# A change to a kernel

A Trainium2 kernel in raw Bass. Each change is traced through the code before it is run; then its result is given, and at the end why.

## The inputs

The reference program's inputs, by name, type and shape:

~~~text
x: float32 [625, 512]
src: int32 [10000]
dst: int32 [10000]
L0_gnn_W: float32 [512, 512]
L0_gnn_b_w: float32 [512]
L0_gnn_a: float32 [1024]
L0_gnn_b_a: float32 []
L0_ffn_rw: float32 [7, 512]
L0_ffn_rb: float32 [7]
L0_ffn_w1: float32 [8, 512, 2048]
L0_ffn_b1: float32 [8, 2048]
L0_ffn_w2: float32 [8, 2048, 512]
L0_ffn_b2: float32 [8, 512]
~~~

## The kernel

This version passes the check below. Parts that the changes do not touch are left out, as marked.

~~~python
from contextlib import ExitStack
import concourse.bass as bass
from concourse import mybir
ALU = mybir.AluOpType
ACT = mybir.ActivationFunctionType
F32 = mybir.dt.float32
F32R = mybir.dt.float32r
F16 = mybir.dt.float16
I32 = mybir.dt.int32
P = 128
N = 625
TB = 125
NB = N // TB
D = 512
DK = D // P
E = 8
HID = 2048
HT = HID // P
CW = 512
CH = HID // CW
TC = CW // P
NP = N + 1
HALVES = ((0, 314), (314, 312))
UNITS = 2 * HT
PIECES = DK + TC
EPS = 1e-5
SLOPE = 0.2
FLT_MAX = 3.4028234663852886e38
EDGES = 10000
EC = EDGES // TB
LO_N = 313
OW = 314
# ... lines 33 to 42 stand in the diff
            return scope.enter_context(nc.sbuf_tensor(name, shape, dt))
        def sem(name):
            return ctx.enter_context(nc.semaphore(name))
        y_ps = ctx.enter_context(nc.psum_tensor("y_ps", [P, NB, 512], F32))
        r_ps = ctx.enter_context(nc.psum_tensor("r_ps", [P, 3, 512], F32))
        acc = sb(ctx, "acc", [TB, NB, D])
        xn = sb(ctx, "xn", [TB, NB, D])
        xt_hi = sb(ctx, "xt_hi", [P, DK, NP], F32R)
        xt_lo = sb(ctx, "xt_lo", [P, DK, NP], F32R)
        ident = sb(ctx, "ident", [P, P])
        stats = sb(ctx, "stats", [TB, NB, 6])
        moments = sb(ctx, "moments", [TB, NB, 2])
        var_eps = sb(ctx, "var_eps", [TB, NB])
        minus_half = sb(ctx, "minus_half", [TB, NB])
        rstd = sb(ctx, "rstd", [TB, NB])
        leaf = sb(ctx, "leaf", [TB, NB, E])
        rwt = sb(ctx, "rwt", [P, DK, 8])
        rwt_hi = sb(ctx, "rwt_hi", [P, DK, 8], F32R)
        rwt_lo = sb(ctx, "rwt_lo", [P, DK, 8], F32R)
        rb_bc = sb(ctx, "rb_bc", [TB, 7])
        logits = sb(ctx, "logits", [TB, NB, 7])
        e_neg = sb(ctx, "e_neg", [TB, NB, 7])
        prob = sb(ctx, "prob", [TB, NB, 7, 2])
# ... lines 66 to 78 stand in the diff
            scratch = sb(gnn, "scratch", [TB, D])
            a_bc = sb(gnn, "a_bc", [TB, 2, D])
            bw_bc = sb(gnn, "bw_bc", [TB, D])
            ba_bc = sb(gnn, "ba_bc", [TB, 1])
            s_dst = sb(gnn, "s_dst", [TB, NB])
# ... lines 84 to 101 stand in the diff
                wg_hi = sb(early, "wg_hi", [P, DK, D], F32R)
# ... lines 103 to 120 stand in the diff
        x_in = sem("x_in")
        edges_in = sem("edges_in")
# ... lines 123 to 128 stand in the diff
        consts_ready = sem("consts_ready")
        iota_ready = sem("iota_ready")
        dve_seq = sem("dve_seq")
        ve_ready = sem("ve_ready")
        rstd_ready = sem("rstd_ready")
        xn_ready = sem("xn_ready")
        tp_done = sem("tp_done")
        xt_hi_ready = sem("xt_hi_ready")
        xt_ready = sem("xt_ready")
        wg_hi_ready = sem("wg_hi_ready")
        wg_ready = sem("wg_ready")
        hg_done = sem("hg_done")
        h32_ready = sem("h32_ready")
        hg_hi_ready = sem("hg_hi_ready")
        hg_ready = sem("hg_ready")
        oh_ready = sem("oh_ready")
# ... lines 145 to 151 stand in the diff
        ex_max = sem("ex_max")
        ex_ready = sem("ex_ready")
        attn_ready = sem("attn_ready")
        attn_hi_ready = sem("attn_hi_ready")
        attn_lo_ready = sem("attn_lo_ready")
        agg_done = sem("agg_done")
        den_done = sem("den_done")
        den_read = sem("den_read")
        rt_hi_ready = sem("rt_hi_ready")
        rt_ready = sem("rt_ready")
        router_done = sem("router_done")
        logits_ready = sem("logits_ready")
        e_neg_ready = sem("e_neg_ready")
        w_hi_ready = sem("w_hi_ready")
        w_ready = sem("w_ready")
        b1_ready = sem("b1_ready")
        h_done = sem("h_done")
        gelu_done = sem("gelu_done")
        h_hi_ready = sem("h_hi_ready")
        h_ready = sem("h_ready")
        l2_done = sem("l2_done")
        y_done = sem("y_done")
        y_added = sem("y_added")
        b2_added = sem("b2_added")
        w1_v = w1.rearrange("e (k p) n -> e p k n", p=P)
        w2_v = w2.rearrange("e (t p) n -> e p t n", p=P)
        block = ctx.enter_context(nc.Block())
        @block.sync
        def _(sp):
# ... lines 181 to 187 stand in the diff
            sp.dma_start(ba_bc[:], b_a.partition_broadcast(TB)).then_inc(vec_in, 16)
            def load_chunk(e, c):
                slot = c % 2
                sp.dma_start(w_raw[slot][:, 0:DK, :], w1_v[bass.ds(e, 1), :, :, c * CW:(c + 1) * CW]
# ... lines 192 to 208 stand in the diff
            with sp.Fori(1, E) as e:
                for c in range(CH):
                    sp.wait_ge(w_ready, e * (CH * PIECES) + PIECES * (c - 1))
                    load_chunk(e, c)
            for b in range(NB):
                sp.wait_ge(y_added, NB * E + b + 1)
                sp.dma_start(out[b * TB:(b + 1) * TB, :], acc[:, b, :]).then_inc(out_written, 16)
# ... lines 216 to 239 stand in the diff
                                   ALU.pow).then_inc(rstd_ready, 1)
        @block.scalar
        def _(act):
            act.wait_ge(wg_in, 16)
            for k in range(DK):
                act.activation(wg_hi[:, k, :], wg_raw[:, k, :], ACT.Copy).then_inc(wg_hi_ready, 1)
            def transposed_hi(first):
                for b in range(NB):
                    act.wait_ge(tp_done, first + b + 1)
                    act.activation(xt_hi[:, :, b * TB:(b + 1) * TB],
                                   r_ps[:, TP_BANK[first + b], 0:DK * TB].rearrange("p (k n) -> p k n", k=DK),
                                   ACT.Copy).then_inc(xt_hi_ready, 1)
            def counts_to_int(gr):
                for jb in range(NB):
# ... lines 254 to 290 stand in the diff
            def expert(e, last):
                act.wait_ge(b1_ready, e + 1)
                for c in range(CH):
                    for t in range(TC):
                        j = TC * c + t
                        for hf, (n0, nw) in enumerate(HALVES):
                            u = 2 * j + hf
                            act.wait_ge(h_done, e * UNITS + u + 1)
                            if j >= 2:
                                act.wait_ge(h_ready, e * UNITS + u - 3)
                            act.activation(g[:, j % 2, n0:n0 + nw], r_ps[:, u % 3, 0:nw], ACT.Gelu,
                                           bias=b1_now[:, j:j + 1]).then_inc(gelu_done, 1)
                        if last and c == CH - 1:
                            continue
                        for m in (2 * t, 2 * t + 1):
# ... lines 306 to 308 left out
                            if c == CH - 1 and m == PIECES - 1:
                                act.wait_ge(gelu_done, e * UNITS + UNITS)
                            act.activation(w_hi[s][:, m, :], w_raw[s][:, m, :], ACT.Copy).then_inc(w_hi_ready, 1)
                if not last:
                    act.activation(b1_now[:], b1_sb[:, bass.ds(e * HT + HT, HT)], ACT.Copy).then_inc(b1_ready, 1)
            act.activation(b1_now[:], b1_sb[:, 0:HT], ACT.Copy).then_inc(b1_ready, 1)
            with act.Fori(0, E - 1) as e:
                expert(e, False)
            expert(E - 1, True)
        @block.vector
        def _(dve):
            seq = [0]
            def landed():
                seq[0] += 1
                return seq[0]
            def layernorm_stats(b):
                dve.bn_stats(stats[:, b, :], acc[:, b, :]).then_inc(dve_seq, 1)
                dve.wait_ge(dve_seq, landed())
                dve.bn_aggr(moments[:, b, :], stats[:, b, :]).then_inc(dve_seq, 1)
                dve.wait_ge(dve_seq, landed())
            def layernorm_apply(b):
                dve.tensor_scalar(xn[:, b, :], acc[:, b, :], moments[:, b, 0:1], rstd[:, b:b + 1],
                                  ALU.subtract, ALU.mult).then_inc(xn_ready, 1)
            def transposed_lo(i):
                b = i % NB
                dve.wait_ge(xt_hi_ready, i + 1)
                dve.tensor_tensor(xt_lo[:, :, b * TB:(b + 1) * TB],
# ... lines 336 to 374 stand in the diff
            dve.tensor_scalar(upper[:], edge_f[:, 1, :], float(LO_N), None, ALU.is_ge).then_inc(dve_seq, 1)
            dve.wait_ge(dve_seq, landed())
            dve.scalar_tensor_tensor(dst_lo[:], upper[:], -float(LO_N), edge_f[:, 1, :], ALU.mult,
                                     ALU.add).then_inc(dve_seq, 1)
            landed()
# ... lines 380 to 454 stand in the diff
                    dve.wait_ge(agg_done, b + 1)
                    dve.scalar_tensor_tensor(acc[:, b, :], y_ps[0:TB, b, :], rden[:, b:b + 1], acc[:, b, :],
                                             ALU.mult, ALU.add).then_inc(y_added, 1)
                    dve.wait_ge(y_added, b + 1)
                    layernorm_stats(b)
                    dve.tensor_scalar(var_eps[:, b:b + 1], moments[:, b, 1:2], EPS, None, ALU.add).then_inc(ve_ready, 1)
                if b >= 1:
                    dve.wait_ge(rstd_ready, 1 + b)
                    layernorm_apply(b - 1)
            for b in range(NB):
                transposed_lo(NB + b)
            dve.wait_ge(router_done, 1)
            for b in range(NB):
                i = dve.tensor_tensor(logits[:, b, :], r_ps[0:TB, 1, 8 * b:8 * b + 7], rb_bc[:], ALU.add)
            i.then_inc(logits_ready, 1)
            dve.wait_ge(e_neg_ready, 1)
            dve.tensor_scalar(e_neg[:], e_neg[:], 1.0, None, ALU.add).then_inc(dve_seq, 1)
            dve.wait_ge(dve_seq, landed())
            dve.reciprocal(prob[:, :, :, 1], e_neg[:]).then_inc(dve_seq, 1)
            dve.wait_ge(dve_seq, landed())
            dve.tensor_scalar(prob[:, :, :, 0], prob[:, :, :, 1], -1.0, 1.0, ALU.mult, ALU.add).then_inc(dve_seq, 1)
            dve.wait_ge(dve_seq, landed())
            for m in range(4):
                dve.tensor_tensor(pair[:, :, m], prob[:, :, 0, m // 2], prob[:, :, 1 + m // 2, m % 2],
                                  ALU.mult).then_inc(dve_seq, 1)
                landed()
            dve.wait_ge(dve_seq, seq[0])
            for n in range(E):
                dve.tensor_tensor(leaf[:, :, n], pair[:, :, n // 2], prob[:, :, 3 + n // 2, n % 2],
                                  ALU.mult).then_inc(dve_seq, 1)
                landed()
            dve.wait_ge(dve_seq, seq[0])
            def expert(e, last):
                for c in range(CH):
                    for t in range(TC):
                        j = TC * c + t
                        for hf, (n0, nw) in enumerate(HALVES):
                            u = 2 * j + hf
                            cols = slice(n0, n0 + nw)
                            dve.wait_ge(gelu_done, e * UNITS + u + 1)
                            if hf == 0 and j >= 2:
                                dve.wait_ge(l2_done, e * (HT - 1) + j - 1)
                            dve.tensor_copy(h_hi[:, j % 2, cols], g[:, j % 2, cols]).then_inc(h_hi_ready, 1)
                            dve.wait_ge(h_hi_ready, e * UNITS + u + 1)
                            dve.tensor_tensor(h_lo[:, j % 2, cols], g[:, j % 2, cols],
                                              h_hi[:, j % 2, cols].bitcast(F32), ALU.subtract).then_inc(h_ready, 1)
# ... lines 501 to 506 stand in the diff
                                                     ALU.mult, ALU.add).then_inc(b2_added, 1)
                        if last and c == CH - 1:
                            continue
                        for m in (2 * t, 2 * t + 1):
                            s = (c + 1) % 2
                            dve.wait_ge(w_hi_ready, e * (CH * PIECES) + PIECES * (c + 1) + m + 1)
                            dve.tensor_tensor(w_lo[s][:, m, :], w_raw[s][:, m, :], w_hi[s][:, m, :].bitcast(F32),
                                              ALU.subtract).then_inc(w_ready, 1)
                dve.wait_ge(b2_added, e * NB + NB)
                for b in range(NB):
                    dve.wait_ge(y_done, e * NB + b + 1)
                    dve.scalar_tensor_tensor(acc[:, b, :], y_ps[0:TB, b, :], leaf[:, b, bass.ds(e, 1)], acc[:, b, :],
                                             ALU.mult, ALU.add).then_inc(y_added, 1)
            with dve.Fori(0, E - 1) as e:
                expert(e, False)
            expert(E - 1, True)
        @block.tensor
        def _(pe):
            def product(out_ap, lhs, rhs, start, stop):
                pe.matmul(out_ap, lhs[0], rhs[0], start=start, stop=False)
                pe.matmul(out_ap, lhs[0], rhs[1], start=False, stop=False)
                return pe.matmul(out_ap, lhs[1], rhs[0], start=False, stop=stop)
            def transpose_block(i):
                b = i % NB
                pe.wait_ge(xn_ready, i + 1)
                for k in range(DK):
# ... lines 533 to 563 stand in the diff
                    pe.wait_ge(h32_ready, b - 2)
                for k in range(DK):
                    cols = slice(b * TB, (b + 1) * TB)
# ... lines 567 to 634 stand in the diff
                        cols = slice(n0, n0 + nw)
                        wc = slice(t * P, (t + 1) * P)
                        m = product(r_ps[:, u % 3, 0:nw], (w_hi[s][:, k, wc], w_lo[s][:, k, wc]),
                                    (xt_hi[:, k, cols], xt_lo[:, k, cols]), k == 0, k == DK - 1)
                    m.then_inc(h_done, 1)
            def output(e, j):
                s, t = (j // TC) % 2, j % TC
                pe.wait_ge(w_ready, e * (CH * PIECES) + PIECES * (j // TC) + DK + t + 1)
                pe.wait_ge(h_ready, e * UNITS + 2 * j + 2)
                if j == 0:
                    pe.wait_ge(y_added, e * NB + NB)
                for b in range(NB):
                    cols = slice(b * TB, (b + 1) * TB)
                    m = product(y_ps[0:TB, b, :], (h_hi[:, j % 2, cols], h_lo[:, j % 2, cols]),
                                (w_hi[s][:, DK + t, :], w_lo[s][:, DK + t, :]), j == 0, j == HT - 1)
                    if j == HT - 1:
                        m.then_inc(y_done, 1)
                if j < HT - 1:
                    m.then_inc(l2_done, 1)
            with pe.Fori(0, E) as e:
                hidden(e, 0)
                for j in range(1, HT):
# ... lines 657 to 664 stand in the diff
    import concourse.bacc as bacc
    from concourse.bass_utils import run_bass_kernel_spmd
    rw = np.asarray(L0_ffn_rw)
    rw_t = rw.reshape(rw.shape[0], DK, P).transpose(2, 1, 0).reshape(P, -1)
    b1_t = np.asarray(L0_ffn_b1).reshape(E * HT, P).T
    ins = {
        "x": x, "src": src, "dst": dst, "w_gnn": L0_gnn_W, "b_w": L0_gnn_b_w, "a_vec": L0_gnn_a,
        "b_a": np.asarray(L0_gnn_b_a).reshape(1), "rw_t": rw_t, "rb": L0_ffn_rb, "w1": L0_ffn_w1, "b1_t": b1_t,
        "w2": L0_ffn_w2, "b2": L0_ffn_b2,
    }
    nc = bacc.Bacc("TRN2", target_bir_lowering=False, num_devices=1)
    arrays, args = {}, {}
    for name, value in ins.items():
# ... lines 678 to 680 left out
    args["out"] = nc.dram_tensor("out_x", (N, D), F32, kind="ExternalOutput").ap()
# ... lines 682 to 684 left out
~~~

## The check

Each version is built for the chip and then run in the instruction-level simulator with its race detector on. The run must end, and the outputs must be finite and agree with the reference within bounds. A version can fail by a data race, a semaphore race, a deadlock, NaN or inf, wrong values, a read of memory that it has not written, or a refusal by the build. The simulator fills memory that was never written with NaN and refuses most reads of bytes that still belong to an earlier tile.

## Change 1, to the kernel above

~~~diff
--- before.py
+++ after.py
@@ -33,10 +33,11 @@
 SW = 626
 FIELD = 4096.0
 FIELD_BITS = 12
-OH_SLOTS = 4
-GROUPS = (28, 28, 24)
-CONSTS = 7
-assert sum(GROUPS) == EC and max(GROUPS) * TB < FIELD and all(g % OH_SLOTS == 0 for g in GROUPS)
+STEP = 4
+OH_SLOTS = 8
+GROUPS = (7, 7, 6)
+CONSTS = 8
+assert sum(GROUPS) * STEP == EC and max(GROUPS) * STEP * TB < FIELD and OH_SLOTS % STEP == 0
 def gnn_ffn_kernel(nc, x, src, dst, w_gnn, b_w, a_vec, b_a, rw_t, rb, w1, b1_t, w2, b2, out):
     with ExitStack() as ctx:
         def sb(scope, name, shape, dt=F32):
@@ -66,13 +67,12 @@
         pair = sb(ctx, "pair", [TB, NB, 4])
         b1_sb = sb(ctx, "b1_sb", [P, E * HT])
         b1_now = sb(ctx, "b1_now", [P, HT])
-        b2_bc = sb(ctx, "b2_bc", [TB, E, D])
         w_raw = [sb(ctx, "w_raw0", [P, PIECES, CW])]
         w_hi = [sb(ctx, "w_hi0", [P, PIECES, CW], F32R)]
         w_lo = [sb(ctx, "w_lo0", [P, PIECES, CW], F32R)]
         with ExitStack() as gnn:
-            wg_raw = sb(gnn, "wg_raw", [P, DK, D])
-            count = sb(gnn, "count", [TB, NB, N])
+            wg_raw = w_raw[0][:, 0:DK, :]
+            count = sb(gnn, "count", [TB, NB, 2, OW], I32)
             hg_hi = sb(gnn, "hg_hi", [TB, NB, D], F32R)
             hg_lo = sb(gnn, "hg_lo", [TB, NB, D], F32R)
             h32 = sb(gnn, "h32", [TB, 2, D])
@@ -84,18 +84,19 @@
             s_src = sb(gnn, "s_src", [TB, NB])
             s_src_b = sb(gnn, "s_src_b", [TB, NB])
             s_src_s = sb(gnn, "s_src_s", [TB, NB])
+            s_bc = sb(gnn, "s_bc", [TB, NP])
+            diag = sb(gnn, "diag", [TB, NB, TB])
+            ex_lin = sb(gnn, "ex_lin", [TB, NB, NP])
+            ex_sl = sb(gnn, "ex_sl", [TB, 2, NP])
             ones_f = sb(gnn, "ones_f", [TB, TB])
-            ones_2 = sb(gnn, "ones_2", [TB, 2], F32)
             ones_r = sb(gnn, "ones_r", [TB, 2], F32R)
             iota_src = sb(gnn, "iota_src", [TB, SW], F16)
-            iota_i = sb(gnn, "iota_i", [TB, SW], I32)
             edge_i = sb(gnn, "edge_i", [TB, 2, EC], I32)
             edge_f = sb(gnn, "edge_f", [TB, 2, EC])
             upper = sb(gnn, "upper", [TB, EC])
             dst_lo = sb(gnn, "dst_lo", [TB, EC])
             dst_val = sb(gnn, "dst_val", [TB, EC])
             den = sb(gnn, "den", [TB, NB])
-            den_zero = sb(gnn, "den_zero", [TB, NB])
             den_safe = sb(gnn, "den_safe", [TB, NB])
             rden = sb(gnn, "rden", [TB, NB])
             with ExitStack() as early:
@@ -103,18 +104,15 @@
                 wg_lo = sb(early, "wg_lo", [P, DK, D], F32R)
                 oh_src = sb(early, "oh_src", [TB, OH_SLOTS, SW], F16)
                 oh_dst = sb(early, "oh_dst", [TB, OH_SLOTS, OW], F16)
-                packed = sb(early, "packed", [TB, NB, OW], I32)
-                cnt_up = sb(early, "cnt_up", [TB, NB, OW], I32)
-                cnt_dn = sb(early, "cnt_dn", [TB, NB, OW], I32)
             with ExitStack() as late:
-                attn_hi = sb(late, "attn_hi", [TB, NB, N], F32R)
-                attn_lo = sb(late, "attn_lo", [TB, NB, N], F32R)
-                diag = sb(late, "diag", [TB, NB, TB])
-                s_bc = sb(late, "s_bc", [TB, N])
-                ex = sb(late, "ex", [TB, 2, 2, N])
+                attn_hi = sb(late, "attn_hi", [TB, NB, NP], F32R)
+                attn_lo = sb(late, "attn_lo", [TB, NB, NP], F32R)
+            packed = sb(gnn, "packed", [TB, NB, OW], I32)
+            count_new = sb(gnn, "count_new", [TB, NB, 2, OW], I32)
         w_raw.append(sb(ctx, "w_raw1", [P, PIECES, CW]))
         w_hi.append(sb(ctx, "w_hi1", [P, PIECES, CW], F32R))
         w_lo.append(sb(ctx, "w_lo1", [P, PIECES, CW], F32R))
+        b2_bc = sb(ctx, "b2_bc", [TB, E, D])
         g = sb(ctx, "g", [P, 2, NP])
         h_hi = sb(ctx, "h_hi", [P, 2, NP], F32R)
         h_lo = sb(ctx, "h_lo", [P, 2, NP], F32R)
@@ -123,6 +121,7 @@
         wg_in = sem("wg_in")
         vec_in = sem("vec_in")
         ffn_vec_in = sem("ffn_vec_in")
+        b2_in = sem("b2_in")
         w_in = [sem("w_in0"), sem("w_in1")]
         out_written = sem("out_written")
         pool_seq = sem("pool_seq")
@@ -145,7 +144,9 @@
         oh_used = sem("oh_used")
         cnt_done = sem("cnt_done")
         packed_ready = sem("packed_ready")
-        packed_used = sem("packed_used")
+        fields_ready = sem("fields_ready")
+        count_added = sem("count_added")
+        scores_ready = sem("scores_ready")
         diag_ready = sem("diag_ready")
         sbc_done = sem("sbc_done")
         sbc_copied = sem("sbc_copied")
@@ -181,7 +182,7 @@
             sp.dma_start(edge_i[:, 0, :], src.rearrange("(p c) -> p c", c=EC)).then_inc(edges_in, 16)
             sp.dma_start(edge_i[:, 1, :], dst.rearrange("(p c) -> p c", c=EC)).then_inc(edges_in, 16)
             sp.dma_start(acc[:], x.rearrange("(b p) d -> p b d", p=TB)).then_inc(x_in, 16)
-            sp.dma_start(wg_raw[:], w_gnn.rearrange("(k p) n -> p k n", p=P)).then_inc(wg_in, 16)
+            sp.dma_start(wg_raw, w_gnn.rearrange("(k p) n -> p k n", p=P)).then_inc(wg_in, 16)
             sp.dma_start(bw_bc[:], b_w.partition_broadcast(TB)).then_inc(vec_in, 16)
             sp.dma_start(a_bc[:, 0, :], a_vec[0:D].partition_broadcast(TB)).then_inc(vec_in, 16)
             sp.dma_start(a_bc[:, 1, :], a_vec[D:2 * D].partition_broadcast(TB)).then_inc(vec_in, 16)
@@ -192,17 +193,18 @@
                              .rearrange("e p k n -> p (e k) n")).then_inc(w_in[slot], 16)
                 sp.dma_start(w_raw[slot][:, DK:PIECES, :], w2_v[bass.ds(e, 1), :, c * TC:(c + 1) * TC, :]
                              .rearrange("e p t n -> p (e t) n")).then_inc(w_in[slot], 16)
+            sp.wait_ge(wg_ready, DK)
             load_chunk(0, 0)
             sp.wait_ge(consts_ready, CONSTS)
             sp.dma_start(rwt[:, :, 0:7], rw_t.rearrange("p (k n) -> p k n", k=DK)).then_inc(ffn_vec_in, 16)
             sp.dma_start(rb_bc[:], rb.partition_broadcast(TB)).then_inc(ffn_vec_in, 16)
             sp.dma_start(b1_sb[:], b1_t).then_inc(ffn_vec_in, 16)
-            sp.dma_start(b2_bc[:].rearrange("p e d -> p (e d)"),
-                         b2.rearrange("e d -> (e d)").partition_broadcast(TB)).then_inc(ffn_vec_in, 16)
             sp.wait_ge(agg_done, NB)
             sp.wait_ge(den_read, NB)
             sp.wait_ge(xt_ready, NB + 1)
             load_chunk(0, 1)
+            sp.dma_start(b2_bc[:].rearrange("p e d -> p (e d)"),
+                         b2.rearrange("e d -> (e d)").partition_broadcast(TB)).then_inc(b2_in, 16)
             for c in (2, 3):
                 sp.wait_ge(w_ready, PIECES * (c - 1))
                 load_chunk(0, c)
@@ -216,24 +218,38 @@
             sp.wait_ge(out_written, 16 * NB)
         @block.gpsimd
         def _(pool):
-            pool.iota(iota_i[:], [[1, SW]], base=0, channel_multiplier=0).then_inc(pool_seq, 1)
+            pool.iota(iota_src[:], [[1, SW]], base=0, channel_multiplier=0,
+                      allow_small_or_imprecise_dtypes=True).then_inc(iota_ready, 1)
+            pool.memset(ident[:], 0.0).then_inc(pool_seq, 1)
             pool.wait_ge(pool_seq, 1)
-            pool.tensor_copy(iota_src[:], iota_i[:]).then_inc(iota_ready, 1)
-            pool.memset(ident[:], 0.0).then_inc(pool_seq, 1)
-            pool.wait_ge(pool_seq, 2)
             pool.affine_select(out=ident[:], in_=ident[:], compare_op=ALU.not_equal, fill=1.0, base=0,
                                pattern=[[-1, P]], channel_multiplier=1).then_inc(consts_ready, 1)
             pool.memset(minus_half[:], -0.5).then_inc(consts_ready, 1)
             pool.memset(ones_f[:], 1.0).then_inc(consts_ready, 1)
-            pool.memset(ones_2[:], 1.0).then_inc(pool_seq, 1)
-            pool.wait_ge(pool_seq, 3)
-            pool.tensor_copy(ones_r[:], ones_2[:]).then_inc(consts_ready, 1)
+            pool.memset(ones_r[:].bitcast(F32), 1.0).then_inc(consts_ready, 1)
             pool.memset(xt_hi[:, :, N:NP].bitcast(F32), 0.0).then_inc(consts_ready, 1)
             pool.memset(xt_lo[:, :, N:NP].bitcast(F32), 0.0).then_inc(consts_ready, 1)
             pool.memset(rwt[:, :, 7:8], 0.0).then_inc(consts_ready, 1)
+            pool.memset(s_bc[:, N:NP], 0.0).then_inc(consts_ready, 1)
             pool.wait_ge(consts_ready, CONSTS)
             pool.wait_ge(ve_ready, 1)
             pool.tensor_tensor(rstd[:], var_eps[:], minus_half[:], ALU.pow).then_inc(rstd_ready, 1)
+            for k in range(DK):
+                pool.wait_ge(wg_hi_ready, k + 1)
+                pool.tensor_tensor(wg_lo[:, k, :], wg_raw[:, k, :], wg_hi[:, k, :].bitcast(F32),
+                                   ALU.subtract).then_inc(wg_ready, 1)
+            for b in range(NB):
+                pool.wait_ge(hg_hi_ready, b + 1)
+                pool.tensor_tensor(hg_lo[:, b, :], h32[:, b % 2, :], hg_hi[:, b, :].bitcast(F32),
+                                   ALU.subtract).then_inc(hg_ready, 1)
+            pool.wait_ge(fields_ready, 4)
+            pool.tensor_tensor(count[:], count[:], count_new[:], ALU.add).then_inc(count_added, 1)
+            for m in range(PIECES):
+                pool.wait_ge(w_hi_ready, m + 1)
+                pool.tensor_tensor(w_lo[0][:, m, :], w_raw[0][:, m, :], w_hi[0][:, m, :].bitcast(F32),
+                                   ALU.subtract).then_inc(w_ready, 1)
+            pool.wait_ge(rt_hi_ready, 1)
+            pool.tensor_tensor(rwt_lo[:], rwt[:], rwt_hi[:].bitcast(F32), ALU.subtract).then_inc(rt_ready, 1)
             for b in range(NB):
                 pool.wait_ge(ve_ready, 2 + b)
                 pool.tensor_tensor(rstd[:, b:b + 1], var_eps[:, b:b + 1], minus_half[:, b:b + 1],
@@ -254,37 +270,40 @@
                     if jb < NB - 1:
                         act.wait_ge(cnt_done, (NB - 1) * gr + jb + 1)
                     else:
-                        act.wait_ge(oh_used, sum(GROUPS[:gr + 1]))
+                        act.wait_ge(oh_used, STEP * sum(GROUPS[:gr + 1]))
                     if gr >= 1 and jb == 0:
-                        act.wait_ge(packed_used, gr)
+                        act.wait_ge(fields_ready, 2 * gr)
                     act.activation(packed[:, jb, :], y_ps[0:TB, jb, 0:OW], ACT.Copy).then_inc(packed_ready, 1)
+            def exponentials(jb):
+                act.activation(ex_lin[:, jb, :], s_bc[:], ACT.Exp, bias=s_src_b[:, jb:jb + 1]).then_inc(ex_ready, 1)
+                if jb >= 2:
+                    act.wait_ge(ex_max, jb - 1)
+                act.activation(ex_sl[:, jb % 2, :], s_bc[:], ACT.Exp, bias=s_src_s[:, jb:jb + 1],
+                               scale=SLOPE).then_inc(ex_ready, 1)
+            transposed_hi(0)
             counts_to_int(0)
-            transposed_hi(0)
             for b in range(NB):
                 act.wait_ge(h32_ready, b + 1)
                 act.activation(hg_hi[:, b, :], h32[:, b % 2, :], ACT.Copy).then_inc(hg_hi_ready, 1)
+            act.wait_ge(sbc_done, 1)
+            act.wait_ge(consts_ready, CONSTS)
+            act.activation(s_bc[:, 0:4 * TB], r_ps[0:TB, 1, 0:4 * TB], ACT.Copy).then_inc(sbc_copied, 1)
+            act.activation(s_bc[:, 4 * TB:N], r_ps[0:TB, 2, 0:TB], ACT.Copy).then_inc(sbc_copied, 1)
+            act.wait_ge(sbc_copied, 2)
+            act.wait_ge(scores_ready, 1)
+            exponentials(0)
+            counts_to_int(1)
+            for jb in range(1, NB):
+                exponentials(jb)
             act.wait_ge(w_in[0], 32)
             for m in range(PIECES):
                 act.activation(w_hi[0][:, m, :], w_raw[0][:, m, :], ACT.Copy).then_inc(w_hi_ready, 1)
-            act.wait_ge(ffn_vec_in, 64)
+            act.wait_ge(ffn_vec_in, 48)
             act.activation(rwt_hi[:], rwt[:], ACT.Copy).then_inc(rt_hi_ready, 1)
-            counts_to_int(1)
             counts_to_int(2)
-            act.wait_ge(sbc_done, 1)
-            act.activation(s_bc[:, 0:4 * TB], r_ps[0:TB, 1, 0:4 * TB], ACT.Copy).then_inc(sbc_copied, 1)
-            act.activation(s_bc[:, 4 * TB:N], r_ps[0:TB, 2, 0:TB], ACT.Copy).then_inc(sbc_copied, 1)
-            act.wait_ge(sbc_copied, 2)
             for jb in range(NB):
-                if jb >= 2:
-                    act.wait_ge(attn_ready, jb - 1)
-                act.activation(ex[:, jb % 2, 0, :], s_bc[:], ACT.Exp, bias=s_src_b[:, jb:jb + 1]).then_inc(ex_ready, 1)
-                act.activation(ex[:, jb % 2, 1, :], s_bc[:], ACT.Exp, bias=s_src_s[:, jb:jb + 1],
-                               scale=SLOPE).then_inc(ex_ready, 1)
-                if jb >= 1:
-                    act.wait_ge(attn_ready, jb)
-                    act.activation(attn_hi[:, jb - 1, :], count[:, jb - 1, :], ACT.Copy).then_inc(attn_hi_ready, 1)
-            act.wait_ge(attn_ready, NB)
-            act.activation(attn_hi[:, NB - 1, :], count[:, NB - 1, :], ACT.Copy).then_inc(attn_hi_ready, 1)
+                act.wait_ge(attn_ready, jb + 1)
+                act.activation(attn_hi[:, jb, :], ex_lin[:, jb, :], ACT.Copy).then_inc(attn_hi_ready, 1)
             transposed_hi(NB)
             act.wait_ge(logits_ready, 1)
             act.activation(e_neg[:], logits[:], ACT.Exp, scale=-1.0).then_inc(e_neg_ready, 1)
@@ -336,39 +355,39 @@
                                   r_ps[:, TP_BANK[i], 0:DK * TB].rearrange("p (k n) -> p k n", k=DK),
                                   xt_hi[:, :, b * TB:(b + 1) * TB].bitcast(F32), ALU.subtract).then_inc(xt_ready, 1)
             def by_step(ap):
-                return ap.rearrange("p (i s) -> p i s", s=OH_SLOTS)
-            def one_hot_step(i, wait_free):
-                for s in range(OH_SLOTS):
+                return ap.rearrange("p (i s) -> p i s", s=STEP)
+            def one_hot_step(i, half, wait_free):
+                for c in range(STEP):
+                    s = half * STEP + c
                     if wait_free:
-                        dve.wait_ge(oh_used, i * OH_SLOTS + s - (OH_SLOTS - 1))
+                        dve.wait_ge(oh_used, i * STEP + c - (OH_SLOTS - 1))
                     col = bass.ds(i, 1)
-                    dve.tensor_scalar(oh_src[:, s, :], iota_src[:], by_step(edge_f[:, 0, :])[:, col, s], None,
+                    dve.tensor_scalar(oh_src[:, s, :], iota_src[:], by_step(edge_f[:, 0, :])[:, col, c], None,
                                       ALU.is_equal)
-                    dve.tensor_scalar(oh_dst[:, s, :], iota_src[:, 0:OW], by_step(dst_lo[:])[:, col, s],
-                                      by_step(dst_val[:])[:, col, s],
+                    dve.tensor_scalar(oh_dst[:, s, :], iota_src[:, 0:OW], by_step(dst_lo[:])[:, col, c],
+                                      by_step(dst_val[:])[:, col, c],
                                       ALU.is_equal, ALU.mult).then_inc(oh_ready, 1)
-            def one_hots(gr):
-                first = sum(GROUPS[:gr]) // OH_SLOTS
-                if gr == 0:
-                    one_hot_step(0, False)
-                    first = 1
-                with dve.Fori(first, sum(GROUPS[:gr + 1]) // OH_SLOTS) as i:
-                    one_hot_step(i, True)
-            def decode(gr):
+            def unpack(gr):
+                to = count if gr == 0 else count_new
                 dve.wait_ge(packed_ready, NB * (gr + 1))
-                dve.tensor_scalar(cnt_up[:], packed[:], FIELD_BITS, None, ALU.logical_shift_right).then_inc(dve_seq, 1)
-                landed()
-                dve.tensor_scalar(cnt_dn[:], packed[:], int(FIELD) - 1, None, ALU.bitwise_and).then_inc(packed_used, 1)
-                dve.wait_ge(dve_seq, seq[0])
-                dve.wait_ge(packed_used, gr + 1)
-                for field, a, b in ((cnt_up, LO_N, N), (cnt_dn, 0, LO_N)):
-                    if gr == 0:
-                        i = dve.tensor_copy(count[:, :, a:b], field[:, :, 0:b - a])
-                    else:
-                        i = dve.tensor_tensor(count[:, :, a:b], count[:, :, a:b], field[:, :, 0:b - a], ALU.add)
-                    i.then_inc(dve_seq, 1)
-                    landed()
-                dve.wait_ge(dve_seq, seq[0])
+                dve.tensor_scalar(to[:, :, 1, :], packed[:], FIELD_BITS, None,
+                                  ALU.logical_shift_right).then_inc(fields_ready, 1)
+                dve.tensor_scalar(to[:, :, 0, :], packed[:], int(FIELD) - 1, None,
+                                  ALU.bitwise_and).then_inc(fields_ready, 1)
+            def scores(b):
+                dve.wait_ge(hg_done, b + 1)
+                if b >= 2:
+                    dve.wait_ge(hg_ready, b - 1)
+                dve.tensor_tensor(h32[:, b % 2, :], r_ps[0:TB, (b + 2) % 3, :], bw_bc[:], ALU.add).then_inc(h32_ready, 1)
+                dve.wait_ge(h32_ready, b + 1)
+                for s, half in ((s_dst, 0), (s_src, 1)):
+                    dve.tensor_tensor_reduce(out=scratch[:], in0=h32[:, b % 2, :], in1=a_bc[:, half, :], scale=1.0,
+                                             scalar=0.0, op0=ALU.mult, op1=ALU.add,
+                                             accum_out=s[:, b:b + 1]).then_inc(dve_seq, 1)
+                    dve.wait_ge(dve_seq, landed())
+            def exp_max(jb):
+                dve.wait_ge(ex_ready, 2 * jb + 2)
+                dve.tensor_tensor(ex_lin[:, jb, :], ex_lin[:, jb, :], ex_sl[:, jb % 2, :], ALU.max).then_inc(ex_max, 1)
             dve.wait_ge(edges_in, 32)
             dve.tensor_copy(edge_f[:], edge_i[:]).then_inc(dve_seq, 1)
             dve.wait_ge(dve_seq, landed())
@@ -380,75 +399,69 @@
             dve.tensor_scalar(dst_val[:], upper[:], FIELD - 1.0, 1.0, ALU.mult, ALU.add).then_inc(dve_seq, 1)
             dve.wait_ge(dve_seq, landed())
             dve.wait_ge(iota_ready, 1)
-            dve.wait_ge(consts_ready, CONSTS)
-            one_hots(0)
+            one_hot_step(0, 0, False)
+            one_hot_step(1, 1, False)
             dve.wait_ge(x_in, 16)
             for b in range(NB):
                 layernorm_stats(b)
             dve.tensor_scalar(var_eps[:], moments[:, :, 1], EPS, None, ALU.add).then_inc(ve_ready, 1)
-            for k in range(DK):
-                dve.wait_ge(wg_hi_ready, k + 1)
-                dve.tensor_tensor(wg_lo[:, k, :], wg_raw[:, k, :], wg_hi[:, k, :].bitcast(F32),
-                                  ALU.subtract).then_inc(wg_ready, 1)
+            one_hot_step(2, 0, True)
             dve.wait_ge(rstd_ready, 1)
             for b in range(NB):
                 layernorm_apply(b)
+            one_hot_step(3, 1, True)
+            one_hot_step(4, 0, True)
             for b in range(NB):
                 transposed_lo(b)
-            decode(0)
+            one_hot_step(5, 1, True)
+            one_hot_step(6, 0, True)
+            one_hot_step(7, 1, True)
             dve.wait_ge(vec_in, 64)
             for b in range(NB):
-                dve.wait_ge(hg_done, b + 1)
-                dve.tensor_tensor(h32[:, b % 2, :], r_ps[0:TB, (b + 2) % 3, :], bw_bc[:], ALU.add).then_inc(h32_ready, 1)
-                dve.wait_ge(h32_ready, b + 1)
-                for s, half in ((s_dst, 0), (s_src, 1)):
-                    dve.tensor_tensor_reduce(out=scratch[:], in0=h32[:, b % 2, :], in1=a_bc[:, half, :], scale=1.0,
-                                             scalar=0.0, op0=ALU.mult, op1=ALU.add,
-                                             accum_out=s[:, b:b + 1]).then_inc(dve_seq, 1)
-                    dve.wait_ge(dve_seq, landed())
-                dve.wait_ge(hg_hi_ready, b + 1)
-                dve.tensor_tensor(hg_lo[:, b, :], h32[:, b % 2, :], hg_hi[:, b, :].bitcast(F32),
-                                  ALU.subtract).then_inc(hg_ready, 1)
+                scores(b)
+                if b == 0:
+                    unpack(0)
+                one_hot_step(8 + b, b % 2, True)
+            for b in range(NB):
+                dve.tensor_scalar(diag[:, b, :], ident[0:TB, 0:TB], s_dst[:, b:b + 1], None,
+                                  ALU.mult).then_inc(diag_ready, 1)
             dve.tensor_scalar(s_src_b[:], s_src[:], ba_bc[:, 0:1], None, ALU.add).then_inc(dve_seq, 1)
             dve.wait_ge(dve_seq, landed())
-            dve.tensor_scalar(s_src_s[:], s_src_b[:], SLOPE, None, ALU.mult).then_inc(dve_seq, 1)
-            dve.wait_ge(dve_seq, landed())
-            one_hots(1)
-            decode(1)
-            one_hots(2)
+            dve.tensor_scalar(s_src_s[:], s_src_b[:], SLOPE, None, ALU.mult).then_inc(scores_ready, 1)
+            one_hot_step(13, 1, True)
+            one_hot_step(14, 0, True)
+            one_hot_step(15, 1, True)
+            unpack(1)
+            for i in range(16, 20):
+                one_hot_step(i, i % 2, True)
+                exp_max(i - 16)
+            exp_max(NB - 1)
+            dve.wait_ge(count_added, 1)
             dve.wait_ge(oh_used, EC)
-            decode(2)
-            for b in range(NB):
-                dve.tensor_scalar(diag[:, b, :], ident[0:TB, 0:TB], s_dst[:, b:b + 1], None,
-                                  ALU.mult).then_inc(diag_ready, 1)
-            for m in range(PIECES):
-                dve.wait_ge(w_hi_ready, m + 1)
-                dve.tensor_tensor(w_lo[0][:, m, :], w_raw[0][:, m, :], w_hi[0][:, m, :].bitcast(F32),
-                                  ALU.subtract).then_inc(w_ready, 1)
-            dve.wait_ge(rt_hi_ready, 1)
-            dve.tensor_tensor(rwt_lo[:], rwt[:], rwt_hi[:].bitcast(F32), ALU.subtract).then_inc(rt_ready, 1)
             for jb in range(NB + 1):
                 if jb < NB:
-                    dve.wait_ge(ex_ready, 2 * jb + 2)
-                    dve.tensor_tensor(ex[:, jb % 2, 0, :], ex[:, jb % 2, 0, :], ex[:, jb % 2, 1, :],
-                                      ALU.max).then_inc(ex_max, 1)
-                    dve.wait_ge(ex_max, jb + 1)
-                    dve.scalar_tensor_tensor(count[:, jb, :], ex[:, jb % 2, 0, :], FLT_MAX, count[:, jb, :],
+                    dve.wait_ge(packed_ready, 2 * NB + jb + 1)
+                    dve.tensor_scalar(count_new[:, jb, 1, :], packed[:, jb, :], FIELD_BITS, None,
+                                      ALU.logical_shift_right).then_inc(fields_ready, 1)
+                    dve.tensor_scalar(count_new[:, jb, 0, :], packed[:, jb, :], int(FIELD) - 1, None,
+                                      ALU.bitwise_and).then_inc(fields_ready, 1)
+                    dve.wait_ge(fields_ready, 4 + 2 * jb + 2)
+                    dve.tensor_tensor(count[:, jb], count[:, jb], count_new[:, jb], ALU.add).then_inc(dve_seq, 1)
+                    dve.wait_ge(dve_seq, landed())
+                    weights = ex_lin[:, jb, :].rearrange("p (f n) -> p f n", f=2)
+                    dve.scalar_tensor_tensor(weights, weights, FLT_MAX, count[:, jb, :, 0:LO_N],
                                              ALU.min, ALU.mult).then_inc(attn_ready, 1)
                 if jb >= 1:
                     dve.wait_ge(attn_hi_ready, jb)
-                    dve.tensor_tensor(attn_lo[:, jb - 1, :], count[:, jb - 1, :],
+                    dve.tensor_tensor(attn_lo[:, jb - 1, :], ex_lin[:, jb - 1, :],
                                       attn_hi[:, jb - 1, :].bitcast(F32), ALU.subtract).then_inc(attn_lo_ready, 1)
             for b in range(NB + 1):
                 if b < NB:
                     dve.wait_ge(den_done, b + 1)
                     dve.tensor_copy(den[:, b:b + 1], r_ps[0:TB, DEN_BANK[b], 0:1]).then_inc(dve_seq, 1)
                     dve.wait_ge(dve_seq, landed())
-                    dve.tensor_scalar(den_zero[:, b:b + 1], den[:, b:b + 1], 0.0, None,
-                                      ALU.is_equal).then_inc(dve_seq, 1)
-                    dve.wait_ge(dve_seq, landed())
-                    dve.tensor_tensor(den_safe[:, b:b + 1], den[:, b:b + 1], den_zero[:, b:b + 1],
-                                      ALU.add).then_inc(dve_seq, 1)
+                    dve.scalar_tensor_tensor(den_safe[:, b:b + 1], den[:, b:b + 1], 0.0, den[:, b:b + 1],
+                                             ALU.is_equal, ALU.add).then_inc(dve_seq, 1)
                     dve.wait_ge(dve_seq, landed())
                     dve.reciprocal(rden[:, b:b + 1], den_safe[:, b:b + 1]).then_inc(den_read, 1)
                     dve.wait_ge(den_read, b + 1)
@@ -501,6 +514,7 @@
                         if 2 <= j < 2 + NB:
                             b = j - 2
                             if b == 0:
+                                dve.wait_ge(b2_in, 16)
                                 dve.wait_ge(y_added, e * NB + NB)
                             dve.scalar_tensor_tensor(acc[:, b, :], b2_bc[:, bass.ds(e, 1), :].rearrange("p e d -> p (e d)"),
                                                      leaf[:, b, bass.ds(e, 1)], acc[:, b, :],
@@ -533,31 +547,19 @@
                     m = pe.transpose(r_ps[:, TP_BANK[i], k * TB:(k + 1) * TB], xn[:, b, k * P:(k + 1) * P],
                                      ident[0:TB, 0:TB])
                 m.then_inc(tp_done, 1)
-            def count_step(c0, gr, first, last):
-                for s in range(OH_SLOTS):
-                    pe.wait_ge(oh_ready, c0 + s + 1)
+            def count_step(i, half, gr=0, first=False, last=False):
+                for c in range(STEP):
+                    s = half * STEP + c
+                    pe.wait_ge(oh_ready, i * STEP + c + 1)
                     for jb in range(NB):
-                        if gr >= 1 and first and s == 0:
+                        if gr >= 1 and first and c == 0:
                             pe.wait_ge(packed_ready, NB * (gr - 1) + jb + 1)
                         m = pe.matmul(y_ps[0:TB, jb, 0:OW], oh_src[:, s, jb * TB:(jb + 1) * TB], oh_dst[:, s, :],
-                                      start=first and s == 0, stop=last and s == OH_SLOTS - 1)
-                        if last and s == OH_SLOTS - 1 and jb < NB - 1:
+                                      start=first and c == 0, stop=last and c == STEP - 1)
+                        if last and c == STEP - 1 and jb < NB - 1:
                             m.then_inc(cnt_done, 1)
                     m.then_inc(oh_used, 1)
-            def counts(gr):
-                a, b = sum(GROUPS[:gr]), sum(GROUPS[:gr + 1])
-                count_step(a, gr, True, False)
-                with pe.Fori(a + OH_SLOTS, b - OH_SLOTS, OH_SLOTS) as c0:
-                    count_step(c0, gr, False, False)
-                count_step(b - OH_SLOTS, gr, False, True)
-            pe.wait_ge(consts_ready, CONSTS)
-            counts(0)
-            for b in range(NB):
-                if b >= 3:
-                    pe.wait_ge(xt_ready, b - 2)
-                transpose_block(b)
-            pe.wait_ge(wg_ready, DK)
-            for b in range(NB):
+            def hidden_graph(b):
                 if b < 3:
                     pe.wait_ge(xt_ready, b + 3)
                 else:
@@ -567,68 +569,95 @@
                     m = product(r_ps[0:TB, (b + 2) % 3, :], (xt_hi[:, k, cols], xt_lo[:, k, cols]),
                                 (wg_hi[:, k, :], wg_lo[:, k, :]), k == 0, k == DK - 1)
                 m.then_inc(hg_done, 1)
-            counts(1)
-            counts(2)
-            pe.wait_ge(h32_ready, NB)
+            pe.wait_ge(consts_ready, CONSTS)
+            count_step(0, 0, gr=0, first=True)
+            for i in range(1, 4):
+                count_step(i, i % 2)
+            for b in range(NB):
+                if b >= 3:
+                    pe.wait_ge(xt_ready, b - 2)
+                transpose_block(b)
+            for i in range(4, 6):
+                count_step(i, i % 2)
+            count_step(6, 0, gr=0, last=True)
+            pe.wait_ge(wg_ready, DK)
+            for b in range(NB):
+                hidden_graph(b)
+                count_step(7 + b, (b + 1) % 2, gr=1, first=b == 0)
+            count_step(12, 0)
+            pe.wait_ge(h32_ready, NB - 1)
             for b in range(NB):
                 pe.wait_ge(diag_ready, b + 1)
                 m = pe.matmul(r_ps[0:TB, 1 + b // 4, (b % 4) * TB:(b % 4 + 1) * TB], ones_f[:], diag[:, b, :],
                               start=True, stop=True)
             m.then_inc(sbc_done, 1)
+            count_step(13, 1, gr=1, last=True)
+            count_step(14, 0, gr=2, first=True)
+            for i in range(15, 19):
+                count_step(i, i % 2)
+            count_step(19, 1, gr=2, last=True)
             def attend(ib, jb):
                 cols = slice(ib * TB, (ib + 1) * TB)
                 return product(y_ps[0:TB, ib, :], (attn_hi[:, jb, cols], attn_lo[:, jb, cols]),
                                (hg_hi[:, jb, :], hg_lo[:, jb, :]), jb == 0, jb == NB - 1)
             def denominator(ib):
                 if ib >= 3:
-                    pe.wait_ge(den_read, ib - 2)
+                    pe.wait_ge(den_read, DEN_WAIT[ib])
                 for jb in range(NB):
                     for n, part in enumerate((attn_hi, attn_lo)):
                         m = pe.matmul(r_ps[0:TB, DEN_BANK[ib], 0:2], part[:, jb, ib * TB:(ib + 1) * TB], ones_r[:],
                                       start=jb == 0 and n == 0, stop=jb == NB - 1 and n == 1)
                 m.then_inc(den_done, 1)
-            pe.wait_ge(packed_ready, NB * len(GROUPS))
             pe.wait_ge(hg_ready, NB)
             pe.wait_ge(sbc_copied, 2)
             for jb in range(NB):
                 pe.wait_ge(attn_lo_ready, jb + 1)
-                for ib in (0, 1):
+                for ib in range(3):
+                    pe.wait_ge(packed_ready, 2 * NB + ib + 1)
                     m = attend(ib, jb)
                     if jb == NB - 1:
                         m.then_inc(agg_done, 1)
             denominator(0)
             denominator(1)
-            for ib in range(2, NB):
+            denominator(2)
+            for ib in (3, 4):
+                pe.wait_ge(packed_ready, 2 * NB + ib + 1)
                 for jb in range(NB):
                     m = attend(ib, jb)
                 m.then_inc(agg_done, 1)
                 denominator(ib)
                 if ib == 3:
-                    pe.wait_ge(den_read, 3)
+                    pe.wait_ge(den_read, 2)
                     transpose_block(NB)
-            pe.wait_ge(den_read, 4)
-            transpose_block(NB + 1)
-            pe.wait_ge(den_read, 5)
-            transpose_block(NB + 2)
-            for b in (3, 4):
-                pe.wait_ge(xt_ready, NB + b - 2)
-                transpose_block(NB + b)
-            pe.wait_ge(rt_ready, 1)
-            pe.wait_ge(xt_ready, NB + 3)
-            for b in range(NB):
-                pe.wait_ge(xt_ready, NB + b + 1)
+            def router(b):
                 for k in range(DK):
                     cols = slice(b * TB, (b + 1) * TB)
                     m = product(r_ps[0:TB, 1, 8 * b:8 * b + 8], (xt_hi[:, k, cols], xt_lo[:, k, cols]),
                                 (rwt_hi[:, k, :], rwt_lo[:, k, :]), k == 0, k == DK - 1)
-            m.then_inc(router_done, 1)
-            pe.wait_ge(logits_ready, 1)
+                return m
+            pe.wait_ge(den_read, 4)
+            transpose_block(NB + 1)
+            pe.wait_ge(xt_ready, NB + 1)
+            transpose_block(NB + 2)
+            pe.wait_ge(den_read, 5)
+            transpose_block(NB + 3)
+            pe.wait_ge(rt_ready, 1)
+            pe.wait_ge(xt_ready, NB + 3)
+            for b in range(3):
+                router(b)
+            transpose_block(NB + 4)
+            pe.wait_ge(xt_ready, NB + 4)
+            router(3)
+            pe.wait_ge(xt_ready, NB + 5)
+            router(4).then_inc(router_done, 1)
             def hidden(e, j):
                 s, t = (j // TC) % 2, j % TC
                 if t == 0:
                     pe.wait_ge(w_ready, e * (CH * PIECES) + PIECES * (j // TC) + DK)
                 for hf, (n0, nw) in enumerate(HALVES):
                     u = 2 * j + hf
+                    if u == 1:
+                        pe.wait_ge(logits_ready, 1)
                     if u >= 3:
                         pe.wait_ge(gelu_done, e * UNITS + u - 2)
                     for k in range(DK):
@@ -657,8 +686,9 @@
                     hidden(e, j)
                     output(e, j - 1)
                 output(e, HT - 1)
-TP_BANK = (0, 1, 2, 0, 1, 2, 0, 1, 2, 0)
-DEN_BANK = (0, 1, 2, 0, 1)
+TP_BANK = (0, 1, 2, 0, 1, 1, 0, 1, 2, 0)
+DEN_BANK = (0, 1, 2, 0, 2)
+DEN_WAIT = (0, 0, 0, 1, 3)
 def kernel(x, src, dst, L0_gnn_W, L0_gnn_b_w, L0_gnn_a, L0_gnn_b_a, L0_ffn_rw, L0_ffn_rb, L0_ffn_w1, L0_ffn_b1,
            L0_ffn_w2, L0_ffn_b2):
     import numpy as np
~~~

### Trace

1. The hunks, in order.
 - Constants: STEP=4, OH_SLOTS=8, GROUPS=(7,7,6), CONSTS=8.
 - Context and first gnn buffers: `b2_bc` moves to the tail; `wg_raw` becomes a view of `w_raw[0]`; `count` becomes I32 [125,5,2,314].
 - gnn buffers: `s_bc`, `diag`, `ex_lin`, `ex_sl` are added; `ones_2`, `iota_i`, `den_zero` are removed.
 - Scopes: `early` keeps `wg_hi`, `wg_lo`, `oh_src`, `oh_dst`; `late` keeps `attn_hi`, `attn_lo`; `packed` and `count_new` are entered on `gnn` after both.
 - Semaphores: `b2_in`, `fields_ready`, `count_added`, `scores_ready` come in; `packed_used` goes.
 - SP: `load_chunk(0, 0)` waits for `wg_ready`; the `b2_bc` load follows `load_chunk(0, 1)`.
 - Pool: direct fp16 iota, memsets, and the low parts of wg, hg, w_lo[0] and rwt.
 - ACT: new order, `exponentials`, attn_hi from ex_lin.
 - DVE: interleaved one-hot steps, `unpack`, `scores`, `exp_max`, new attention loop, shorter den chain.
 - DVE expert: a wait on `b2_in`.
 - PE: interleaved counts, hidden graph, diag sums, attend over three ib, router, hidden.
 - Tables: TP_BANK, DEN_BANK, DEN_WAIT.

2. Group arithmetic. 20 steps of 4 columns give 80 = EC, and 7*4*125 = 3500 < 4096. PE marks first at steps 0, 7, 14 and last at 6, 13, 19, matching (7,7,6). ACT's last-jb waits are oh_used 28, 56, 80. The counts agree.

3. One-hot slot reuse. Step i=2, c=0 waits oh_used 8-7=1, the release of slot 0 by column 0. Step 8, c=3 waits 32+3-7=28, the end of PE step 6. Step 19, c=3 waits 76+3-7=72, the end of step 17, which used half 1 too. Each wait names the previous user of that slot.

4. Is there a cycle among DVE, PE and ACT? PE step 6 ends group 0 from one-hots of steps 0 to 6, written before `scores`. ACT's `counts_to_int(0)` follows `transposed_hi(0)`, whose transposes PE issues before step 4. DVE `unpack(0)` waits packed_ready 5, needing cnt_done 4 and oh_used 28, both met by step 6. In the middle, DVE step 9 needs oh_used up to 32, PE step 7, whose wait is packed_ready 1..5. `scores(2)` waits hg_ready 1, from Pool after ACT's first hg_hi. Late, DVE step 15 needs oh_used 56, PE step 13, behind diag_ready 5, which DVE has already posted. `exponentials(2)` waits ex_max 1, posted after step 16, which needs oh_used 60, step 14, gated by packed_ready 6..10 from `counts_to_int(1)`, placed before `exponentials(1)`. No cycle appears.

5. wg_raw shares bytes with w_raw[0]. SP issues `sp.wait_ge(wg_ready, DK)` before `load_chunk(0, 0)`. Pool's wg_lo[k] read of wg_raw comes after wg_hi_ready k+1, so wg_ready 4 covers both the ACT and Pool reads. Closed.

6. Column 625. `s_bc[:, N:NP]` is memset under consts_ready, and ACT waits CONSTS before using s_bc. Upper field column 312 would be node 625, which no edge names, so its count is 0 and the product is finite. `weights` is [125,2,313], matching `count[:, jb, :, 0:LO_N]`. Closed by shape and value.

7. PSUM reuse by the diag sums. Bank 1 holds hidden graph b=2 and bank 2 holds b=3 ((3+2)%3=2). `pe.wait_ge(h32_ready, NB - 1)` = 4 covers both reads. hidden_graph(4) sits in bank 0. Closed.

8. Now the scopes. `sb` is `scope.enter_context(nc.sbuf_tensor(...))`, so leaving `with ExitStack() as early:` gives its bytes back, and `late` takes them again; the code relies on this, as it does for w_raw1 after gnn. Where does `packed = sb(gnn, "packed", ...)` fall? It is entered after `late` has closed as well. No gnn allocation lies between early's first tensor and packed, so packed starts where wg_hi and attn_hi start, if freed space is taken from the same point.

9. Bytes from that base.
 - early: wg_hi 0..8192, wg_lo 8192..16384, oh_src 16384..26400 (1252 per slot), oh_dst 26400..31424.
 - late: attn_hi 0..12520, attn_lo about 12520..25040.
 - new: packed 0..6280 (5*314*4), count_new about 6280..18840.
 So packed lies inside wg_hi and attn_hi; count_new lies on the rest of wg_hi, all of wg_lo, and oh_src slots 0 and 1.

10. Are the shared bytes ordered? Group 0: ACT writes `packed[:, jb, :]` after `cnt_done` jb+1 (jb<4) or oh_used 28. PE posts those in step 6 and then issues `hidden_graph(0)`, which reads `wg_hi[:, k, :]`, and so on to b=4. ACT waits on no `hg_done` before these writes. Packed 0..6280 covers wg_hi k=0..2 (2048 bytes each) and part of k=3. Nothing orders the ACT writes against the PE reads. PE step 7 does wait for packed_ready, but hidden_graph(0) precedes it and hidden_graph(1) to (4) follow it, so those later ones read overwritten weights.

11. Does the same happen later? `unpack(1)` writes count_new over oh_src bytes 16384 to about 18840, slots 0 and 1, after step 14 has put fresh one-hots in half 0. PE step 14 waits only for oh_ready and packed_ready, so DVE's write and PE's read are unordered. In the last loop ACT writes attn_hi[0] at 0..2504 after attn_ready 1, while DVE reads packed[1] at 1256..2512 after packed_ready 12 only. Those are unordered too.

12. Could the buffers be disjoint instead? That needs the allocator to avoid free bytes. Context buffers before gnn come to about 92,000 bytes, gnn without packed and count_new about 72,000, early 31,424 and the two buffers 18,840: roughly 214,000 against about 208 KiB (212,992), at the edge, so a disjoint placement would be doubtful anyway. The exact total depends on padding and is not needed, since the scopes put these buffers on freed bytes.

13. Remaining places. den_safe as (den is_equal 0) + den equals the old result. DEN_BANK 0,1,2,0,2 with DEN_WAIT 1 and 3 covers banks 0 and 2. TP_BANK index 5 is bank 1 and PE waits den_read 2; index 6 is bank 0 and waits 4. The router writes bank 1 after xt_ready 8, so bank 1's last transposed_lo read is past. GpSimd touches no PSUM in its new work, which the Trainium skill's PSUM page forbids. `b2_in` is waited at b==0 and persists at 16.

14. Weighing. The semaphore counts, slots and PSUM banks hold. The fault is the placement of `packed` and `count_new` on bytes of live buffers. The first meeting is ACT's packed write against PE's wg_hi read in the hidden graph, present on every schedule as an unordered pair; wrong values would follow. With the race detector on, the forecast is a data race in SBUF, with a space refusal only as a remote alternative.

Verdict before the run: it fails with a data race (chance of passing: 7 in 100).

### Result

The version read memory that it had not written, or went out of bounds.

~~~text
RuntimeError: Attempt to read data for sbuf tensor wg_hi (id: 57) accessed memory that's potentially conflicting with
  - packed (line 44, 
~~~

## Trying a fix

Step 10 found this: the message, cut after packed's line, has `wg_hi` read where `packed` now lies. Step 11's overlaps need mending too. `packed` needs bytes apart from both scopes; `count_new` may reuse wg bytes but not attention bytes. Separating both from `early` would reach about 214,700 bytes.

~~~diff
--- before.py
+++ after.py
@@ -100,4 +100,5 @@
             den_safe = sb(gnn, "den_safe", [TB, NB])
             rden = sb(gnn, "rden", [TB, NB])
+            packed = sb(gnn, "packed", [TB, NB, OW], I32)
             with ExitStack() as early:
                 wg_hi = sb(early, "wg_hi", [P, DK, D], F32R)
@@ -106,8 +107,7 @@
                 oh_dst = sb(early, "oh_dst", [TB, OH_SLOTS, OW], F16)
             with ExitStack() as late:
+                count_new = sb(late, "count_new", [TB, NB, 2, OW], I32)
                 attn_hi = sb(late, "attn_hi", [TB, NB, NP], F32R)
                 attn_lo = sb(late, "attn_lo", [TB, NB, NP], F32R)
-            packed = sb(gnn, "packed", [TB, NB, OW], I32)
-            count_new = sb(gnn, "count_new", [TB, NB, 2, OW], I32)
         w_raw.append(sb(ctx, "w_raw1", [P, PIECES, CW]))
         w_hi.append(sb(ctx, "w_hi1", [P, PIECES, CW], F32R))
~~~

`packed` shares nothing with `early` or `late`. `count_new` covers only `wg_hi` and part of `wg_lo`, and its first write follows `scores(4)`, which waits for `hg_done` 5. The attention buffers reach the one-hot bytes only after `oh_used` EC. The peak is about 92,200 + 72,200 + 6,280 + 37,600 = 208,280 bytes, under about 208 KiB. Padding or a fault hidden by the early stop remains the risk; the traced semaphores look sound, so passing is likelier than not. Chance of passing: 80 in 100.

The patched version passed the check.

The pass confirms that the placement was the fault; the patched version was not run on a chip. The patch cures it, adds no wait and keeps the new schedule. `count_new` still shares bytes with `wg_hi` and `wg_lo`; that is safe because its first write comes after the `hg_done` wait in `scores(4)`. Moving `count_new` was not tested alone. For "about 214,700 bytes" and "208,280", the unpadded sums are 214,452 and 208,068.

## Why change 1 failed

The deciding rule comes from the check's statement: most reads of bytes that belong to another tensor are refused. `count_step(7, ..., gr=1, first=True)` waits for `packed_ready` 1 to 5 before `hidden_graph(1)` is issued, so blocks 1 to 4 read after the overwrite. The cut message does not show which read of `wg_hi` was refused.

Before the change `packed` had its own bytes inside `early`, and its last decode preceded the attention writes.

A chip would be harmed (not run): by the code's own waits the matmuls would use count bits as weights.

The trace in hindsight. Steps 8 to 10 reached the right bytes and the right pair. Step 14 went wrong in naming the kind: it called the write "present on every schedule as an unordered pair". Among PE's reads that fits only `hidden_graph(0)`; Pool's reads of `wg_hi` for `wg_lo`, which the trace did not weigh, are not ordered before ACT's writes either. For blocks 1 to 4, `pe.wait_ge(packed_ready, NB * (gr - 1) + jb + 1)` in step 7 of the counts puts ACT's writes before PE's reads, so nothing races there; PE simply reads another tensor's data. Step 10's sentence "Nothing orders the ACT writes against the PE reads" is false for the same blocks. Step 10 had written "read overwritten weights", yet step 14 did not weigh the refused read that the stated check names.

Step 12 left the disjoint total at "roughly 214,000"; summed without padding, it is 214,452, which is about 1,600 over, so that placement could not fit.

Step 11's further faults, `count_new` over `oh_src` and `packed[1]` against `attn_hi[0]`, were not reported. It also missed that DVE writes `attn_lo[0]` (bytes about 12520 to 15024) in pass 1 of the last loop and `count_new[2]` (about 11304 to 13816) over it in pass 2, before PE's last reads of `attn_lo[0]`. The patched version has none of these: `packed` has its own bytes, and `count_new` shares none with `oh_src` or the attention buffers.

To carry over. When a buffer is entered after a nested scope has closed, compare its bytes and first write with the last read of the closed scope's tensors. If a wait orders that write before such a read, and the closed scope's tensor does not write those bytes again in between, expect, for most reads, a refused read of another tensor's data rather than a race.
